# A change to a kernel

A Trainium2 kernel in raw Bass. Each change is traced through the code before it is run; then its result is given, and at the end why.

## The inputs

The reference program's inputs, by name, type and shape:

~~~text
L0_attn_a_x: float32 [8, 512, 128]
L0_attn_a_Wq: float32 [128, 128]
L0_attn_a_bq: float32 [128]
L0_attn_a_Wk: float32 [128, 128]
L0_attn_a_bk: float32 [128]
L0_attn_a_Wv: float32 [128, 128]
L0_attn_a_bv: float32 [128]
L0_attn_a_Wr: float32 [128, 512]
L0_attn_a_br: float32 [512]
L0_attn_a_Wo: float32 [128, 128]
L0_attn_a_bo: float32 [128]
L0_attn_b_W_qkv: float32 [768, 128]
L0_attn_b_W_proj: float32 [128, 256]
L0_attn_b_lambda_q1: float32 [8]
L0_attn_b_lambda_q2: float32 [8]
L0_attn_b_lambda_k1: float32 [8]
L0_attn_b_lambda_k2: float32 [8]
L0_ffn_Wg: float32 [128, 8]
L0_ffn_bg: float32 [8]
L0_ffn_W1: float32 [8, 128, 512]
L0_ffn_b1: float32 [8, 512]
L0_ffn_W2: float32 [8, 512, 128]
L0_ffn_b2: float32 [8, 128]
~~~

## The kernel

This version passes the check below. Parts that the changes do not touch are left out, as marked.

~~~python
from contextlib import ExitStack
import numpy as np
import concourse.bass as bass
from concourse import mybir
F32 = mybir.dt.float32
F16 = mybir.dt.float16
BF16 = mybir.dt.bfloat16
I32 = mybir.dt.int32
U32 = mybir.dt.uint32
ALU = mybir.AluOpType
ACT = mybir.ActivationFunctionType
AX = mybir.AxisListType.X
# ... lines 13 to 15 left out
T = B * S
NE = 8
FH = 512
FT = 4 * 7 + NE - 1
REG = 7 * S + 128
ROWW = 259
EPS = 1e-5
WEW = FH + 4 * D + D
BIAS = {"bv": (0, 128), "bo": (128, 128), "bg": (256, 8)}
BIASW = 3
NA, NBT = 6, 4
HLN = 6
DIRECT = 4
DIRECTS = 16 * 12
NB = 2 * B
NG = 4 * B + 8 * B
SCALE_A = float(1.0 / np.sqrt(40.0))
SCALE_B = float(8 ** -0.5)
SEGS = [(0, 3), (3, 8), (8, 14), (14, 16)]
NS = len(SEGS)
BLOCKS = [(k, t) for k, (lo, hi) in enumerate(SEGS) for t in range(4 * (hi - lo) + NE - 1)]
TAIL = [m for m, (k, t) in enumerate(BLOCKS) if k == NS - 1]
NM = len(BLOCKS)
M0 = TAIL[0]
OB = 0
RB = [1, 2, 3, 4, 5, 6, 7]
MOST = {"lead": 6, "score": 3, "smax": 4, "other": 3}
def first_of(b):
    return 4 * b if b < B else 4 * B + 8 * (b - B)
def batch_of(g):
    return g // 4 if g < 4 * B else B + (g - 4 * B) // 8
def end_of(b):
    return first_of(b + 1) - 1
def seg_of(b):
    return [k for k, (lo, hi) in enumerate(SEGS) if lo <= b < hi][0]
def closes(b):
    return b + 1 == SEGS[seg_of(b)][1]
def n_blocks(k):
    n = 4 * (SEGS[k][1] - SEGS[k][0]) + NE - 1
    return n - NE if k == NS - 1 else n
def tiles_of(b):
    n0 = NA * b if b < B else NA * B + NBT * (b - B)
    return range(n0, n0 + (NA if b < B else NBT))
def half_of_pair(g):
    return g < 4 * B and g % 2 == 0
def out_count(g):
    return (g + 1) // 2 if g < 4 * B else 2 * B + g - 4 * B + 1
def needs(g):
    gl, n0 = g - first_of(batch_of(g)), tiles_of(batch_of(g))[0]
    return (n0, n0 + 1, n0 + 2 + gl) if batch_of(g) < B else (n0 + gl // 4, n0 + 2 + gl // 4)
def v_count(b):
    return b + 1 if b < B else B + 2 * (b - B) + 2
def second_half(g):
    return g >= 4 * B and (g - 4 * B) % 8 >= 4
def added(g):
    return 0 if g < 4 * B else 4 * ((g - 4 * B) // 8) + max(0, (g - 4 * B) % 8 - 3)
def copied(sl):
    return DIRECTS if sl else 0
def first_column(n):
    return (n - 1 if n < 3 else n) if n < NA else n % NA
def put_count(n):
    return 48 * (n // HLN)
def quick0(b):
    return b < 2 or b == B
def quick1(b):
    return closes(b)
def tp_count(g):
    return copied(g % 4) + (32 * (g // 4) if g < 4 * B else 32 * (B - 1) + 16 * ((g - 4 * B) // 4 + 1))
AT_COUNT = [b + 1 if b < B else B + 2 * (b - B) + 2 for b in range(NB)]
GD = 17
RTN = 20
def weight_slot(m):
    if m < M0:
        return m % 7
    return f"t{m - M0}" if m < M0 + 5 else (m - 5) % 7
def weight_count(m):
    return 16 * sum(1 for o in range(m + 1) if weight_slot(o) == weight_slot(m))
def weight_before(m):
    old = [o for o in range(m) if weight_slot(o) == weight_slot(m)]
    return old[-1] if old else None
def x_sem(m):
    return (f"ldx{m % 6}", 16 * (m // 6 + 1)) if m < M0 else (f"ldxt{BLOCKS[m][1] % NE}", 16 * (BLOCKS[m][1] // NE + 1))
# ... lines 98 to 104 stand in the diff
    t, n = BLOCKS[m][1], n_blocks(NS - 1)
    return (f"sot{t}", 16) if t < n else ("sot", 16 * NE)
def ends_of_segment(k):
    ms = [m for m in range(NM) if BLOCKS[m][0] == k]
    return ms if k == NS - 1 else ms[-6:]
STAGES = {
    "smax": ("tensor", 0.216), "score": ("tensor", 0.216), "pv": ("tensor", 0.88), "mrow": ("tensor", 0.11), "oturn": ("tensor", 0.44),
    "hturn": ("tensor", 0.44), "feat": ("tensor", 0.86), "vproj": ("tensor", 1.1), "aturn": ("tensor", 0.44), "oproj": ("tensor", 1.1), "gturn": ("tensor", 0.44), "glogit": ("tensor", 0.92),
    "gplace": ("tensor", 0.21), "xturn": ("tensor", 0.11), "up": ("tensor", 0.89), "down": ("tensor", 0.89),
    "lead": ("tensor", 0.86), "lead_hi": ("scalar", 0.69), "lead_lo": ("vector", 0.75), "warm": ("tensor", 0.43),
    "rowmax": ("vector", 1.13), "normal": ("vector", 0.74), "join": ("gpsimd", 0.73), "split": ("gpsimd", 1.85), "ln_stats": ("vector", 1.3),
    "ln_apply": ("gpsimd", 3.14), "ln_apply_q": ("vector", 1.45), "columns": ("vector", 3.0),
    "resid": ("vector", 0.605),
    "gate_max": ("vector", 0.5), "gate_pick": ("vector", 0.3), "gate_slot": ("vector", 0.42), "route": ("vector", 0.47),
    "xcopy": ("scalar", 0.26), "plus_b2": ("vector", 0.35), "silu_b": ("vector", 0.605), "combine": ("vector", 0.27),
    "lambda_sums": ("vector", 0.5), "lambdas": ("vector", 0.3), "bias_parts": ("vector", 0.5),
    "expo": ("scalar", 0.49), "mcopy": ("scalar", 0.18), "ocopy": ("scalar", 0.49), "hcopy": ("scalar", 0.49), "raw": ("scalar", 0.5), "fhi": ("scalar", 0.585),
    "vcopy": ("scalar", 0.58), "b_hi": ("scalar", 1.05), "acopy": ("scalar", 0.49), "gcopy": ("scalar", 0.49),
    "gate_exp": ("scalar", 0.25), "silu_z": ("scalar", 0.48), "weigh": ("scalar", 0.265), "plus_p": ("gpsimd", 0.46), "mix": ("vector", 1.4), "wsum": ("tensor", 0.86), "silu_t": ("scalar", 0.49), "lambda_exp": ("scalar", 0.25),
    "index": ("gpsimd", 0.2), "ln_rstd": ("gpsimd", 1.36), "turned": ("gpsimd", 7.4), "silu_p": ("gpsimd", 2.64), "b_lo": ("gpsimd", 2.27), "scatter": ("gpsimd", 4.9), "send": ("gpsimd", 1.2),
    "xload": ("sync", 0.6), "setup": ("sync", 0.6), "put": ("sync", 1.8), "direct": ("sync", 3.6), "stack": ("sync", 1.2), "mput": ("sync", 0.6), "weights": ("sync", 1.1),
    "rows": ("sync", 1.1), "blank": ("sync", 0.6), "fill": ("sync", 9.0), "weights_b": ("sync", 0.6), "weights_p": ("sync", 0.6),
    "wload": ("sync", 1.0), "wstore": ("sync", 0.6),
}
TURN = 0.097
HOP = {"tensor": 0.21, "vector": 0.13, "scalar": 0.14, "gpsimd": 0.15, "sync": 0.05}
LANDS = {"direct": 2.5, "xload": 4.0, "setup": 3.0, "put": 5.5, "stack": 3.2, "mput": 2.0, "weights": 5.0, "rows": 4.2, "blank": 6.0, "weights_b": 4.0,
         "weights_p": 3.0, "wload": 14.0, "wstore": 8.0, "scatter": 4.0, "fill": 5.0, "send": 4.0}
FROM = [(19.77, 0.35), (33.0, 0.5), (82.0, 0.5), (100.00, 0.10)]
WEIGHT = {"tensor": 0.08, "vector": 0.0, "scalar": 0.0, "gpsimd": 0.0, "sync": 0.0}
def lands(stage, index, hop):
    if stage == "stack" and index[0] < 4 * B:
        return 7.0
    if stage == "put" and index[0] >= NA * B:
        return 2.6
    return LANDS.get(stage, hop)
MAIN = ("smax", "rowmax", "score", "expo", "pv")
ENGINES = ("tensor", "vector", "scalar", "gpsimd", "sync")
def schedule(ticks=False):
    clock = {"tensor": 0.0, "vector": 3.5, "scalar": 3.0, "gpsimd": 5.0, "sync": 1.8}
    order = {e: [] for e in ENGINES}
    ended, ring, marks = {}, {}, []
    rows_free, shape = [0.0] * 4, ["whole"]
    idle = {bank: 0.0 for bank in RB}
    holder = {bank: None for bank in RB}
    asked, blocked = {e: [] for e in ENGINES}, {}
    def after(*events):
        yield ("after", events)
    def do(rank, stage, *index, us=None, engine=None):
        yield from behind(stage, index)
        yield ("do", rank, stage, index, 0, us, engine)
    def fill_bank(rank, stage, *index, us=None):
        yield from behind(stage, index)
        yield ("do", rank, stage, index, 1, us, None)
    def fill_pair(rank, stage, *index):
        yield ("do", rank, stage, index, 2 if index[-1] % 4 < 3 else 1, None, None)
    def free_banks(n):
        best = None
        for bank in idle:
            if all(bank + i in idle for i in range(n)):
                parts = sum(1 for o in (bank - 1, bank + n) if o in idle)
                key = (max(idle[bank + i] for i in range(n)), parts, bank)
                if best is None or key < best:
                    best = key
        return best and (best[0], best[2], n)
    def find_banks(n, t, stage):
        kind = stage if stage in MOST else "other"
        held = sum(1 for bank in RB if bank not in idle and (holder[bank][0] if holder[bank][0] in MOST else "other") == kind)
        most = len(RB) if ("scored", (NG - 1,)) in ended else MOST[kind]
        if held >= most:
            return None
        pair, single = free_banks(2) if n == 2 and held + 2 <= most else None, free_banks(1)
        if single is None:
            return None
        if n == 2 and held > 1 and kind == "smax":
            return pair
        return pair if pair and pair[0] <= max(t, single[0]) else single
    def shape_of(stage, index):
        if stage in ("smax", "score") and index[0] >= 4 * B:
            return "rows"
# ... lines 185 to 189 left out
    def behind(stage, index):
        if stage in ("silu_b", "plus_b2", "silu_p", "silu_z", "combine", "weigh", "plus_p"):
            before = [m for m in range(index[0]) if on_pool(m) == on_pool(index[0])]
# ... lines 193 to 310 left out
    def setups():
        yield from do(-9, "bias_parts")
        ranks = (-9, -5, -4.9, -4.5, -4, -4, -1, 8, 8, 12)
        for i, n in enumerate((1, 4, 1, 1, 1, 1, 5, NS, 4, 2)):
# ... lines 315 to 432 left out
    def batch_ends():
        for b in range(NB):
# ... lines 435 to 468 left out
            if seg_of(b) == NS - 1:
# ... lines 470 to 479 left out
    def scattered(b, rank):
        yield from do(rank, "scatter", b)
        if closes(b) and seg_of(b) < NS - 1:
            yield from after(("route", (seg_of(b), 0)))
            yield from do(rank, "fill", seg_of(b))
    def rank_of(m):
        k, i = BLOCKS[m]
        return FROM[k][0] + FROM[k][1] * i
    def fetch_weights(ms):
        for m in ms:
            k, i = BLOCKS[m]
            rank = rank_of(m) - 1
            if k == NS - 1 and i < 5:
                rank = 60
                yield from after(("scored", (4 * B - 1,)))
            if k < NS - 1 or i >= NE:
                yield from after(("route", (k, 6)))
            yield from after(("wstore", (NE - 1,)))
            if weight_before(m) is not None:
                yield from after(("down", (weight_before(m),)))
            if k < NS - 1 and i > 2:
                yield ("behind", ("rows", (m - 3,)))
            yield from do(rank, "weights", m)
    def fetch_rows(ms):
        for m in ms:
            k, i = BLOCKS[m]
# ... lines 506 to 508 left out
            if k == NS - 1:
# ... lines 510 to 516 left out
            if k < NS - 1 or i >= NE:
                yield from after(("route", (k, 7)))
            yield from do(rank, "rows", m, us=0.46 if k == NS - 1 and i < NE else 1.1)
# ... lines 520 to 526 left out
    def expert(m):
        rank, tail = rank_of(m), BLOCKS[m][0] == NS - 1
        first, back_z = (M0, 6) if tail else (0, 2)
        if late(m):
# ... lines 531 to 545 left out
        if on_pool(m):
# ... lines 547 to 554 left out
        if on_pool(m):
# ... lines 556 to 567 left out
    def step(job, t):
        while True:
# ... lines 570 to 572 left out
            if ask[0] == "do":
                _, rank, stage, index, bank, us, engine = ask
                engine = engine or STAGES[stage][0]
                before, ready, free = last_of.get(job, (None, 0.0, 0.0))
                t = max(t, free if before == engine else ready) + (0.65 if stage == "send" else 0.0)
# ... lines 578 to 663 left out
def build(nc, a):
    with ExitStack() as ctx:
# ... lines 666 to 724 left out
        xs = [nc.dram_tensor(f"xs{i}", [NE * REG + 128, ROWW], F32, kind="Internal").ap() for i in range(NS)]
# ... lines 726 to 740 left out
            def wait_ge(self, name, value):
                if self.past.get(name, 0) < value:
                    self.eng.wait_ge(sem(name), value)
                    self.past[name] = value
# ... lines 745 to 751 left out
        def nth(m):
            return sum(1 for o in range(m + 1) if on_pool(o) == on_pool(m))
        def ready(what, m):
            return f"{what}{'p' if on_pool(m) else 'v'}", nth(m)
# ... lines 756 to 773 left out
        def freed(stage, *index):
            i = index[0]
            return {
# ... lines 777 to 787 left out
                "xturn": lambda: ("xt", i + 1),
                "wsum": lambda: ("mix", 2 * i + 1),
                "smax": lambda: ("mx", reduced[index]),
                "score": lambda: ("exp", scored[index]),
                "up": lambda: ("fz", nth(i)) if on_pool(i) else ("fsv", nth(i)),
                "down": lambda: ("fw", nth(i)) if on_pool(i) else ("fxv", nth(i)),
            }[stage]()
        def bank_of(stage, *index):
            return ring[stage, index][0][0], [freed(before[0], *before[1]) for _, before in ring[stage, index] if before]
        block = ctx.enter_context(nc.Block())
        @block.sync
        def _(eng):
            on = On(eng)
            def direct(g, w):
                on.wait_ge("split", 2 + g)
                if g > 1:
                    on.wait_ge("mr0", 16)
                for o in range(3):
                    i = 1 if o == 2 - w else 0
                    eng.dma_start(SA[96 + 8 * o:104 + 8 * o, g, w], HL[32 * g:32 * g + 32, 1 + w, i, :]).then_inc(sem(f"tp{g}"), 16)
                    eng.dma_start(SA[32 * o:32 * o + 32, g, w], HL[:, 2 + g, i, :]).then_inc(sem(f"tp{g}"), 16)
            def xload(b):
                on.wait_ge(f"scat{b % 4}", 64 * (b // 4))
                if b >= B:
                    for m in ends_of_segment(seg_of(b - B)):
                        on.wait_ge(*sent_sem(m))
                src = x_v if b < B else x2_v
                eng.dma_start(ROW[:, 4 * (b % 4):4 * (b % 4) + 4, 128:256], src[:, 4 * (b % B):4 * (b % B) + 4, :]).then_inc(
                    sem(f"ld_x{b % 4}"), 16)
            def put(n):
                i, done = n % HLN, sem(f"pw{n % HLN}")
                hi, lo = HL[:, i, 0, :], HL[:, i, 1, :]
                if n < NA * B:
                    b, x = n // NA, n % NA
                    on.wait_ge("split", n)
                    if b >= 3:
                        for sl in range(4):
                            on.wait_ge(f"tp{sl}", copied(sl) + 32 * (b - 2))
                    to = qka[b % 2]
                    if x < 2:
                        for o in range(3):
                            at = (384, 864)[x] + 32 * o
                            eng.dma_start(to[:, at:at + 32, :], lo if o == 2 - x else hi).then_inc(done, 16)
                    else:
                        high = HL[:, i, 0:1, :].broadcast_to([128, 2, 512])
                        eng.dma_start(to[x - 2, 0:256, :].rearrange("(o r) n -> r o n", o=2), high).then_inc(done, 16)
                        eng.dma_start(to[x - 2, 480:864, :].rearrange("(o r) n -> r o n", o=3)[:, 0:3:2, :], high).then_inc(done, 16)
                        low = HL[:, i, 1:2, :].broadcast_to([128, 2, 512])
                        eng.dma_start(to[x - 2, 256:960, :].rearrange("(o r) n -> r o n", o=2)[0:128], low).then_inc(done, 16)
                    return
                b, x = B + (n - NA * B) // NBT, (n - NA * B) % NBT
                on.wait_ge("bhi", (n - NA * B) // 2 + 1)
                on.wait_ge("blo", (n - NA * B) // 2 + 1)
                if b >= B + 2:
                    for sl in range(4):
                        on.wait_ge(f"tp{sl}", copied(sl) + 32 * (B - 1) + 32 * (b - 1 - B))
                w, s = x // 2, x % 2
                to = qkb[b % 2][4 * s:4 * s + 4, :, w, :].rearrange("g (j k) n -> (g j) k n", k=32)
                for o in range(3):
                    eng.dma_start(to[:, 8 * o:8 * o + 8, :], lo if o == 2 - w else hi).then_inc(done, 16)
            def stack(g):
                b, sl, gl = batch_of(g), g % 4, g - first_of(batch_of(g))
                on.wait_ge("st", scored_all[g - 4])
                for n in needs(g):
                    on.wait_ge(f"pw{n % HLN}", put_count(n))
                if b < B:
                    for w in range(2):
                        eng.dma_start(SA[0:120, sl, w].rearrange("p j n -> p (j n)"),
                                      qka[b % 2][gl, 480 * w:480 * w + 480, :].rearrange("(p j) n -> p (j n)", j=4)).then_inc(
                            sem(f"tp{sl}"), 16)
                else:
                    on.wait_ge("row24", 32)
                    eng.dma_start(SG[:, sl], qkb[b % 2][gl]).then_inc(sem(f"tp{sl}"), 16)
            def weights(m):
                k, t = BLOCKS[m]
                done = sem(f"ldw{weight_slot(m)}")
                w_ = block_place(m)[0]
                if k == NS - 1 and t < 5:
                    on.wait_ge("st", scored_all[4 * B - 1])
                on.wait_ge("wst0", 16)
# ... lines 868 to 873 stand in the diff
                on.wait_ge("rt", RTN * k + 18)
                at = FT + (t - NE if k == NS - 1 else t)
                v = eng.value_load(ri[0:1, k % 2, at:at + 1], min_val=0, max_val=(NE - 1) * 128)
                eng.dma_start(w_, wx[bass.ds(v, 128), :]).then_inc(done, 16)
            def wload(e):
                if e >= 2:
                    on.wait_ge("mix", 2 * (e - 2) + 2)
                if e >= 7:
                    on.wait_ge("wst0", 16)
                eng.dma_start(WE[:, e % 7, :], a["we"][128 * e:128 * e + 128, :]).then_inc(sem(f"wl{e % 2}"), 16)
                eng.dma_start(TH[:, e % 2, :], a["b1"][e].rearrange("(a n) -> a n", a=1).broadcast_to([128, FH])).then_inc(
                    sem(f"wl{e % 2}"), 16)
            def wstore(e):
                on.wait_ge("mix", 2 * e + 2)
                eng.dma_start(wx[128 * e:128 * e + 128, :], WE[:, e % 7, :]).then_inc(sem("wst" if e else "wst0"), 16)
            def rows(m):
                k, t = BLOCKS[m]
                x_ = block_place(m)[1]
                done, _ = x_sem(m)
                for b in range(max(SEGS[k][0], SEGS[k][1] - 4), SEGS[k][1]):
                    on.wait_ge(f"scat{b % 4}", 64 * (b // 4 + 1))
                if k == NS - 1:
                    on.wait_ge("st", scored_all[NG - 1])
                    on.wait_ge("blank", 16 * NE)
                    if t < NE:
                        eng.dma_start(x_, xs[k][REG * t:REG * t + 128, :]).then_inc(sem(done), 16)
                        return
                    on.wait_ge(*sent_sem(m - NE))
                else:
                    on.wait_ge("fill", 16 * NE * (k + 1))
                    if m >= 6:
                        on.wait_ge(*sent_sem(m - 6))
                on.wait_ge("pad", 16 * NS)
                on.wait_ge("rt", RTN * k + 20)
                at = t - NE if k == NS - 1 else t
                v = eng.value_load(ri[0:1, k % 2, at:at + 1], min_val=0, max_val=NE * REG)
                eng.dma_start(x_, xs[k][bass.ds(v, 128), :]).then_inc(sem(done), 16)
            def fill(k):
                on.wait_ge("rt", RTN * k + 2)
                for i in range(NE):
                    v = eng.value_load(ri[0:1, k % 2, 2 * FT + i:2 * FT + i + 1], min_val=i * REG, max_val=i * REG + 7 * S)
                    eng.dma_start(xs[k][bass.ds(v, 128), :], pad[:, :]).then_inc(sem("fill"), 16)
            def blank(i):
                k = NS - 1
                n = 4 * (SEGS[k][1] - SEGS[k][0])
                eng.dma_start(xs[k][i * REG:i * REG + 128 * n, :].rearrange("(t p) c -> p t c", p=128),
                              pad[:, :].rearrange("p (o c) -> p o c", o=1).broadcast_to([128, n, ROWW])).then_inc(sem("blank"), 16)
            def weights_b():
                on.wait_ge("pr", NA * B - 1)
                eng.dma_start(WA[:, 0:768], a["Wqkv"]).then_inc(sem("ld_wb"), 16)
            def weights_p():
                on.wait_ge("vp", B)
                on.wait_ge("op", B)
                eng.dma_start(WA[:, 768:1024].rearrange("p (c n) -> p c n", c=2), a["Wproj"]).then_inc(sem("ld_wp"), 16)
            def setup(i):
                if i in (0, 4, 5):
                    b = {0: 1, 4: 2, 5: 3}[i]
                    eng.dma_start(ROW[:, 4 * b:4 * b + 4, 128:256], x_v[:, 4 * b:4 * b + 4, :]).then_inc(sem(f"ld_x{b}"), 16)
                elif i == 1:
                    on.wait_ge("one", 2)
                    for sl in range(4):
                        eng.dma_start(SA[120:121, sl, 1].rearrange("p j n -> p (j n)"), one[0:4, 1, :]).then_inc(sem("row120"), 16)
                elif i == 2:
                    on.wait_ge("bs", 5)
                    eng.dma_start(bsd.rearrange("r (p c) -> p r c", p=128), bsp[:, :, :]).then_inc(sem("bsd"), 16)
                elif i == 3:
                    on.wait_ge("bsd", 16)
                    on.wait_ge("bz", 3)
                    eng.dma_start(BS[0:3, :], bsd).then_inc(sem("bsd"), 16)
                elif i == 6:
                    eng.dma_start(WG[:, :], a["Wg"]).then_inc(sem("ld_c"), 16)
                    eng.dma_start(CS[:, :, :], a["cs"]).then_inc(sem("ld_c"), 16)
                    eng.dma_start(c8[:, :], a["c8"]).then_inc(sem("ld_c"), 16)
                    eng.dma_start(e4[:, :], a["e4"]).then_inc(sem("ld_c"), 16)
                    eng.dma_start(tio[:, :], a["tio"]).then_inc(sem("ld_c"), 16)
                elif i == 7:
                    on.wait_ge("bz", 3)
                    for j in range(NS):
                        eng.dma_start(xs[j][NE * REG:NE * REG + 128, :], pad[:, :]).then_inc(sem("pad"), 16)
                elif i == 8:
# ... lines 954 to 961 left out
            eng.dma_start(FB[:, :], a["fb"]).then_inc(sem("ld_wa"), 16)
# ... lines 963 to 967 left out
        def _(eng):
# ... lines 969 to 1135 left out
            def down(m):
                w_, _, _, z, _ = block_place(m)
                bank = bank_for("down", m)
                on.wait_ge(*ready("fs", m))
# ... lines 1140 to 1281 left out
        def _(eng):
# ... lines 1283 to 1410 left out
            def route(k, i):
                b, tl, n, at = SEGS[k][1] - 1, k == NS - 1, n_blocks(k), RTN * k
# ... lines 1413 to 1469 left out
            def plus_b2(m):
# ... lines 1471 to 1473 left out
                eng.scalar_tensor_tensor(out=x_[:, 128:256], in0=w_[:, FH + 4 * D:WEW], scalar=x_[:, 256:257], in1=x_[:, 128:256],
                                         op0=ALU.mult, op1=ALU.add).then_inc(sem("fbp" if on_pool(m) else "fb"), 1)
# ... lines 1476 to 1480 left out
            def combine(m):
                x_ = block_place(m)[1]
                on.wait_ge("fo", m + 1)
                on.wait_ge("fb", nth(m))
# ... lines 1485 to 1515 left out
        def _(eng):
# ... lines 1517 to 1554 left out
            def b_lo(p):
                on.wait_ge("bhi", p + 1)
                for h in range(2):
                    hl = HL[:, (NA * B + 2 * p + h) % HLN, :, :]
                    lo = eng.tensor_tensor(hl[:, 1, :], RT[:, h, 0, :], hl[:, 0, :], ALU.subtract)
# ... lines 1560 to 1565 left out
            def scatter(b):
# ... lines 1567 to 1569 left out
                if k == NS - 1:
# ... lines 1571 to 1574 left out
            def silu_p(m):
                _, _, _, z, th = block_place(m)
                on.wait_ge("fth", m + 1)
                on.wait_ge("fz", nth(m))
                eng.tensor_tensor(th, th, z, ALU.mult).then_inc(sem("fq"), 1)
                on.wait_ge("fq", nth(m))
                eng.tensor_tensor(z, z, th, ALU.add).then_inc(sem("fsp"), 1)
            def plus_p(m):
                x_ = block_place(m)[1]
                on.wait_ge("fw", nth(m))
                on.wait_ge("fbp", nth(m))
                eng.tensor_tensor(x_[:, 128:256], x_[:, 128:256], x_[:, 0:128], ALU.add).then_inc(sem("fxp"), 1)
            def send(m):
                _, x_, _, _, _ = block_place(m)
                done, _ = sent_sem(m)
                dst = x2 if BLOCKS[m][0] < 2 else a["out"]
                on.wait_ge(*ready("fx", m))
# ... lines 1592 to 1614 left out
            for k in range(2, NS):
# ... lines 1616 to 1626 left out
def kernel(**inputs):
# ... lines 1628 to 1641 left out
    fb = np.concatenate([by_row(i[pa + "bq"], 8), by_row(i[pa + "bk"], 8), by_row(i[pa + "br"], 32)]).reshape(NA, 128).T
# ... lines 1643 to 1654 left out
    fb = np.concatenate([fb, lb], axis=1)
    arrays = {
        "lw": lw, "x": i[pa + "x"].reshape(T, D), "Wq": wq, "Wk": wk, "Wv": i[pa + "Wv"], "Wr": wr, "fb": fb,
# ... lines 1658 to 1669 left out
~~~

## The check

Each version is built for the chip and then run in the instruction-level simulator with its race detector on. The run must end, and the outputs must be finite and agree with the reference within bounds. A version can fail by a data race, a semaphore race, a deadlock, NaN or inf, wrong values, a read of memory that it has not written, or a refusal by the build. The simulator fills memory that was never written with NaN and refuses most reads of bytes that still belong to an earlier tile.

## Change 1, to the kernel above

~~~diff
--- before.py
+++ after.py
@@ -98,7 +98,7 @@
 def late(m):
     return M0 - 12 <= m < M0
 def on_pool(m):
-    return 0 < BLOCKS[m][0] < NS - 1 and not late(m)
+    return 0 < BLOCKS[m][0] < NS - 1 and not late(m) and m % 3 != 2
 def sent_sem(m):
     if m < M0:
         return f"so{m % 6}", 16 * (m // 6 + 1)
@@ -868,6 +868,7 @@
                 on.wait_ge("wst", 16 * (NE - 1))
                 if weight_before(m) is not None:
                     on.wait_ge("fo", weight_before(m) + 1)
+                    on.wait_ge(*ready("fb", weight_before(m)))
                 if k == NS - 1 and t < NE:
                     eng.dma_start(w_, wx[128 * t:128 * t + 128, :]).then_inc(done, 16)
                     return
~~~

### Trace

1. Hunk 1 alters `on_pool(m)`: blocks of the middle segments with `m % 3 == 2` leave the Pool set. It touches `nth`, `ready`, `freed` for "up" and "down", the choice of "fbp" or "fb" in `plus_b2`, the wait in `send`, and `behind`. Hunk 2 adds one wait to the sync queue's `weights(m)`: `on.wait_ge(*ready("fb", weight_before(m)))`. It touches semaphore names and counts only, no buffer.

2. Block numbering. `SEGS` has lengths 3, 5, 6 and 2, so the segments have 19, 27, 31 and 15 blocks and `NM` = 92. `M0` = 77, and `late(m)` covers 65 to 76. Before the change the Pool set was 19 to 64. After it, 20, 23, 26, ..., 62 move to the other path. Segment 0 (0 to 18), the late blocks and the tail were never on Pool and stay off it.

3. Do the counts stay consistent after hunk 1? `nth(m)` counts blocks with the same `on_pool` value up to m. For m = 18 it is 19 off Pool. For m = 19 it is 1 on Pool, for m = 20 it is 20 off Pool, and for m = 21 it is 2 on Pool. Both signal names and counts derive from the same predicate. `silu_p` waits "fq" at `nth(m)` and raises "fsp" once per Pool block, so its counts match if Pool blocks are issued in index order. `behind` builds `before = [m for m in range(index[0]) if on_pool(m) == on_pool(index[0])]`, which points at that order; the lines that use it are left out. No mismatch shows here.

4. Does a moved block still get its finish? For m = 20, `plus_b2` raises "fb" and `combine` waits `on.wait_ge("fb", nth(m))`, which is 20. Off-Pool blocks 0 to 18 and 20 give exactly 20 raises. `send(20)` waits `ready("fx", 20)`, which is ("fxv", 20); `freed` for "down" uses "fxv" with the same count. The names agree. The remaining moved work sits in left-out lines of `expert`.

5. What does the new wait protect? `plus_b2(m)` reads `w_[:, FH + 4 * D:WEW]`, part of the weight slot, on VectorE, while `weights` overwrites the slot by DMA. The old wait "fo" is raised by another step, so a wait on `plus_b2` may have a real purpose. The question is which semaphore the added line names.

6. `ready(what, m)` returns `f"{what}{'p' if on_pool(m) else 'v'}", nth(m)`. With "fb" it yields "fbp" for a Pool block and "fbv" for any other. The raise in `plus_b2` is `.then_inc(sem("fbp" if on_pool(m) else "fb"), 1)`. Off Pool the raised name is "fb", not "fbv". `combine` waits on plain "fb" as well, so that is the convention. No printed line increments "fbv".

7. First trips by hand. `weight_slot(m)` is `m % 7` below 77, so m = 0 to 6 have no predecessor and skip the wait. At m = 7 the slot is 0 and `weight_before(7)` is 0. `on_pool(0)` is false because `BLOCKS[0][0]` is 0, and `nth(0)` is 1. The line becomes a wait on "fbv" >= 1. `On.wait_ge` finds `past` 0 below 1 and emits `eng.wait_ge(sem("fbv"), 1)`.

8. Middle and last trips. At m = 26 the predecessor is 19, on Pool: "fbp" >= 1, raised by `plus_b2(19)`. At m = 27 the predecessor is 20, now off Pool: "fbv" >= 20. For m = 91 the slot is (91 - 5) % 7 = 2 and the predecessor is 90, 83 or an earlier user of slot 2, all off Pool in the tail: "fbv" again. The wait at m = 7 already decides.

9. Can the sync queue pass it? The wait sits on the sync sequencer before the DMA for block 7 and before every later sync step. Block 7's weights never load, so its up and down projections cannot run, and later `rows`, `fill` and `xload` steps on that queue never issue. The host-side `schedule` knows only stage events such as ("down", ...), not this name, so its printed lines offer no objection at build. The Trainium skill's page on debugging hangs lists an unsatisfiable semaphore wait among the usual causes of a hang.

10. Could another failure come earlier? Blocks 0 to 6 keep their path and semaphores, and the waits of hunk 2 do not apply to them. Buffers chosen by `block_place` are left out, so a race among moved blocks from m = 20 cannot be judged, and those come after block 7. How `sem` creates names is left out too; names built by f-strings suggest creation on demand.

11. Weighing: the wait on "fbv" at block 7 has no matching increment on any schedule, which ranks above any possible hazard among blocks 20 to 62. The forecast is that the sync engine stops there and the run does not end.

Verdict before the run: it deadlocks (chance of passing: 4 in 100).

### Result

The version deadlocked.

~~~text
DeadlockException: Deadlock detected!
simulate(): machine quiescent with 19 timeline(s) still parked — deadlock:
  Core 0: SP is stuck at I-716 (TensorLoad, kernel.py:877): fbv (Sem152) is 0 and must be >= 1. Nothing found on this core adds to it.
  Core 0: PE is stuck at I-5940 (Matmult, kernel.py:1123): ldx0 (Sem140) is 16 and must be >= 32. SP I-743 (DMACopy, kernel.py:911) would add 16, but comes 9 instructions after I-716, w
~~~

## Trying a fix

Steps 6 and 7 found it: SP stands at block 7's wait for fbv (Sem152), 0 where 1 is needed. PE's ldx0, 16 of 32, awaits a later SP load; that line is cut. The wait must use the names that `plus_b2` raises, "fbp" or "fb".

~~~diff
--- before.py
+++ after.py
@@ -869,5 +869,5 @@
                 if weight_before(m) is not None:
                     on.wait_ge("fo", weight_before(m) + 1)
-                    on.wait_ge(*ready("fb", weight_before(m)))
+                    on.wait_ge("fbp" if on_pool(weight_before(m)) else "fb", nth(weight_before(m)))
                 if k == NS - 1 and t < NE:
                     eng.dma_start(w_, wx[128 * t:128 * t + 128, :]).then_inc(done, 16)
~~~

The wait now names what `plus_b2` raises, and `nth` counts those raises in index order, as `combine` already relies on. Its order before the reload likely held in the passing kernel, so the wait should close no cycle. The new risk is hidden behind block 7: blocks 20, 23 and on to 62 now interleave two paths, and left-out lines of `expert` or `block_place` may count on one path per segment. A pass remains somewhat likelier than not. Chance of passing: 62 in 100.

The patched version passed the check.

The run confirms that the renamed wait ends and that the blocks moved by hunk 1 pass with it; the patched version was not run on a chip. The patch cures the fault and keeps both hunks. Whether `plus_b2` needed this wait was not tested: the kernel before hunk 1 passed without it, so it may add only redundant order, but hunk 1 was not run without it. The other place to mend is the name itself: `fbv` raised in `plus_b2` and awaited in `combine`. The forecast's doubts about `expert` and `block_place` were guesses at left-out lines.

## Why change 1 failed

A wait for at least a count passes only if increments of exactly that semaphore reach the count. For an off-Pool predecessor the added line waits on `fbv`, while `plus_b2` raises `fb`, and the message finds nothing on the core that adds to `fbv`. The Trainium skill's page on debugging hangs lists unsatisfiable semaphore waits as a cause, so a chip would hang too (not run). Before the change `weights(m)` waited on no `plus_b2` count, and `plus_b2` and `combine` agreed on the plain name off Pool.

The trace in hindsight. The forecast of a deadlock was right, and steps 6 and 7 decided it. The message does not name block 7; that follows from `weight_before(7)` = 0 and `nth(0)` = 1.

Step 8 is false in "the predecessor is 90, 83 or an earlier user of slot 2": (90 - 5) % 7 and (83 - 5) % 7 are both 1. The predecessor of 91 is 84, since (84 - 5) % 7 = 2. Block 84 is off Pool, so the name stays the same.

Step 3 leaned on left-out lines of `behind`, and step 10 left `block_place` and `sem` open. The failing run shows that `sem` accepted the new name at build. The patched version passes with the blocks moved by hunk 1, so no second fault showed behind the first in the simulator.

To carry over. When a wait is added through a helper that builds semaphore names, expand the name for each branch and find the `then_inc` that raises exactly that name, including the branch whose name breaks the helper's pattern.
